# A change to a kernel

A Trainium2 kernel in raw Bass. Each change is traced through the code before it is run; then its result is given, and at the end why.

## The inputs

From the reference program:

~~~python
kernel_name = 'mk_decoder_preln_d1_seqx_r4_e64f81'
~~~

The reference program's inputs, by name, type and shape:

~~~text
x: float32 [8, 256, 512]
ctx_2048: float32 [8, 256, 512]
L0_attn_Wq: float32 [512, 512]
L0_attn_Wk: float32 [512, 128]
L0_attn_Wv: float32 [512, 128]
L0_attn_Wo: float32 [512, 512]
L0_xattn_ssm_kernel: float32 [32, 512]
L0_xattn_D: float32 [32]
L0_ffn_w_gate: float32 [2048, 512]
L0_ffn_w_up: float32 [2048, 512]
L0_ffn_w_down: float32 [512, 2048]
L0_ffn_subln_weight: float32 [2048]
~~~

## The kernel

This version passes the check below. Parts that the changes do not touch are left out, as marked.

~~~python
from contextlib import ExitStack
import concourse.bass as bass
from concourse import mybir
ALU = mybir.AluOpType
ACT = mybir.ActivationFunctionType
AX = mybir.AxisListType
BF16 = mybir.dt.bfloat16
F32 = mybir.dt.float32
F32R = mybir.dt.float32r
I32 = mybir.dt.int32
P = 128
B, T, C = 8, 256, 512
TT = T // P
CK = C // P
HKV, G, DH = 4, 4, 32
HQ = HKV * G
NV = TT * HKV
H2, HD = 32, 8
L = C
LB = L // P
PAIRS = HD * (HD + 1) // 2
WIDE = 64
# ... lines 23 to 27 left out
NT = B * TT
WCH = 12
PIECES = WCH * FF // C
EARLY = 9
# ... lines 32 to 36 left out
        self.sem, self.per = sem, per
    def at(self, turn, n):
        return turn * self.per + n
def wait(eng, signal, turn, n):
    eng.wait_ge(signal.sem, signal.at(turn, n))
# ... lines 42 to 47 left out
def attention(nc, ctx, m, x, xt, ctxt, wq, wv, wo, ssm, dskip, wall, krows):
    def sb(name, shape, dt=F32):
        return ctx.enter_context(nc.sbuf_tensor(name, shape, dt))
    def sig(name, per=1):
        return Signal(ctx.enter_context(nc.semaphore(name)), per)
    NH = HKV + HQ
    wq_s, wv_s, wo_s = sb("wq_s", [P, CK, C]), sb("wv_s", [P, CK, P]), sb("wo_s", [P, CK, C])
# ... lines 55 to 57 left out
    ve1, rs1, ve4, rs4 = (sb(n, [P, TT]) for n in ("ve1", "rs1", "ve4", "rs4"))
    sso, ve3, ro = (sb(n, [P, TT]) for n in ("sso", "ve3", "ro"))
    xn2 = sb("xn2", [P, TT, C])
    sq = sb("sq", [P, TT, NH * DH])
    rqk = sb("rqk", [P, TT, NH])
    kscale = sb("kscale", [P, NV])
    xt_first, xt_s = m.qo[:, :, 0, :], m.qo[:, :, B - 1, :]
    qn, vn = sb("qn", [P, TT, C]), sb("vn", [P, TT, P])
    qpart = [m.kv[r].rearrange("p l n -> p (l n)")[:, 0:G * T] for r in range(2)]
    qx = sb("qx", [P, HKV, G * T])
    kparts = sb("kparts", [P, NV, 2, 2, DH])
    kx = sb("kx", [P, HKV, T])
    vo = sb("vo", [P, TT, P])
    pt = m.big.rearrange("p (s k n) -> p s k n", s=TT, k=HKV)
    pts = sb("pts", [P, 6, C])
# ... lines 73 to 75 left out
    wsum, wrec = sb("wsum", [P, 3]), sb("wrec", [P, 3])
    kp, dk = sb("kp", [H2, KROW]), sb("dk", [H2, 1])
    wst = m.wst
    SB, MB, OB, TB = m.ps[:, 0:2, :], m.ps[:, 2:4, :], m.ps[:, 4:6, :], m.ps[:, 6:8, :]
    norms = TB[:, 1, :].rearrange("p (a t n) -> p a t n", t=TT, n=P // 2)
    ssq, ve2, gr, nt = (norms[:, a, :, 0:NH] for a in range(4))
    value_bank, weight_bank = (OB[:, 0, :], SB[:, 1, :]), (OB[:, 1, :], SB[:, 0, :])
    d_wv, d_wq, d_wo, d_x0, d_x1, d_x = (sig(n) for n in ("d_wv", "d_wq", "d_wo", "d_x0", "d_x1", "d_x"))
    d_xt0, d_xt = sig("d_xt0"), sig("d_xt", 16)
    c_xsum, c_xc = sig("c_xsum"), sig("c_xc", CK)
    c_wqsum, c_wvsum, c_wq, c_wv = (sig(n) for n in ("c_wqsum", "c_wvsum", "c_wq", "c_wv"))
    d_k, d_kp = sig("d_k"), sig("d_kp")
    d_qx = [sig(f"d_qx{kv}", 4 * 16) for kv in range(HKV)]
    c_ident, c_half, c_ones, c_pad, c_kp = (sig(n) for n in ("c_ident", "c_half", "c_ones", "c_pad", "c_kp"))
    s_bn1, s_mv1, s_ve1, s_ev1, s_rs1 = sig("s_bn1", 2), sig("s_mv1", 2), sig("s_ve1"), sig("s_ev1"), sig("s_rs1")
    s_q, s_v, s_ps = sig("s_q", 2), sig("s_v"), sig("s_ps", 2 * HKV)
# ... lines 92 to 94 left out
    s_sc, s_e, s_vo, s_den, s_pv = sig("s_sc", 16), sig("s_e", 16), sig("s_vo"), sig("s_den", 2), sig("s_pv", 2)
    s_rd, s_y, s_wo = sig("s_rd", 3), sig("s_y", 3), sig("s_wo", 2)
    s_sso, s_ve3, s_ro, s_x1 = sig("s_sso", 2), sig("s_ve3"), sig("s_ro"), sig("s_x1", 2)
    s_bn2, s_mv2, s_ve4, s_rs4, s_xn2 = sig("s_bn2", 2), sig("s_mv2", 2), sig("s_ve4"), sig("s_rs4"), sig("s_xn2", 2)
    s_q2t, s_q2e = sig("s_q2t", 2), sig("s_q2e", 2)
# ... lines 100 to 107 stand in the diff
        def next_rows(i):
            wait(sp, s_q, i, 2)
            sp.dma_start(xt_s, xt[bass.ds(i + 1, 1)].rearrange("o p k t -> (o p) k t")).then_inc(d_xt.sem, 16)
        def spread_q(i):
            wait(sp, s_qhi, i, 2)
            wait(sp, s_qlo, i, 2)
            for kv in range(HKV):
                for row in range(4):
                    sp.dma_start(qx[row * DH:(row + 1) * DH, kv, :], qpart[row % 2][kv * DH:(kv + 1) * DH, :]
                                 ).then_inc(d_qx[kv].sem, 16)
# ... lines 118 to 139 left out
        with sp.Fori(2, B - 1) as i:
# ... lines 141 to 149 left out
        spread_q(B - 1)
# ... lines 151 to 155 left out
        for r in range(2):
            sp.wait_ge(m.s_kv.sem, r + 1)
            load_context(sp, m, ctxt, 2 + r, r)
    @block.tensor
    def _(pe):
        def column_sums(bank, w, done):
            for k in range(CK):
                mm = pe.matmul(bank, m.ones[:], w[:, k, :], start=(k == 0), stop=(k == CK - 1))
            mm.then_inc(done.sem, 1)
        def v(i, t, rows=xt_s):
            if t == 0 and rows is xt_s:
                wait(pe, d_xt, i - 1, 16)
                wait(pe, s_qhi, i - 1, 1)
                wait(pe, s_qlo, i - 1, 1)
            for k in range(CK):
                mm = pe.matmul(TB[:, 0, t * P:(t + 1) * P], rows[:, k, t * P:(t + 1) * P], wv_s[:, k, :],
                               start=(k == 0), stop=(k == CK - 1))
            if t == TT - 1:
                mm.then_inc(s_v.sem, 1)
        def q(i, t, k, rows=xt_s):
            mm = pe.matmul(MB[:, t, :], rows[:, k, t * P:(t + 1) * P], wq_s[:, k, :],
                           start=(k == 0), stop=(k == CK - 1))
            if k == CK - 1:
                mm.then_inc(s_q.sem, 1)
        def q_transpose(i, after=True):
            wait(pe, s_klo, i, 1)
            for t in range(TT):
                wait(pe, s_qn, i, t + 1)
                if after and t == 0:
                    wait(pe, s_q2e, i - 2, 1)
                for k in range(CK):
                    mm = pe.transpose(TB[:, t, k * P:(k + 1) * P], qn[:, t, k * P:(k + 1) * P], m.ident[:])
                mm.then_inc(s_qt.sem, 1)
        def k_transpose(i):
            for kv in range(HKV):
                for t in range(TT):
                    mm = pe.transpose(MB[:, kv // 2, (kv % 2 * TT + t) * P:(kv % 2 * TT + t + 1) * P],
# ... lines 193 to 201 stand in the diff
            if n >= 2:
# ... lines 203 to 230 stand in the diff
                    wait(pe, s_x1, i - 1, 1)
            for kv in range(HKV):
                mm = pe.matmul(value_bank[gp][kv * DH:(kv + 1) * DH, :], vo[:, s, kv * DH:(kv + 1) * DH],
                               pt[:, s, kv, gp * C:(gp + 1) * C], start=(s == 0), stop=(s == TT - 1))
            if s == TT - 1:
                mm.then_inc(s_pv.sem, 1)
        def project(i, k):
            wait(pe, s_y, i, max(k, 1))
            for t in range(TT):
                mm = pe.matmul(OB[:, t, :], yt[:, k, t * P:(t + 1) * P], wo_s[:, k, :],
# ... lines 241 to 256 stand in the diff
            scores(i, 12)
            sum_values(i, 0, 0, has_prev)
            scores(i, 13)
# ... lines 260 to 284 stand in the diff
        column_sums(OB[:, 0, 0:T], xt_first, c_xsum)
        pe.wait_ge(d_wv.sem, 16)
        pe.wait_ge(c_xc.sem, CK)
        for t in range(TT):
            v(0, t, rows=xt_first)
        pe.wait_ge(d_wq.sem, 16)
        for n in range(TT * CK):
            q(0, n // CK, n % CK, rows=xt_first)
# ... lines 293 to 295 left out
        q_transpose(0, after=False)
        k_transpose(0)
        pe.wait_ge(c_wv.sem, 1)
        pe.wait_ge(c_wq.sem, CK)
        turn(0, has_prev=False)
# ... lines 301 to 314 stand in the diff
        def k_square(i):
            wait(act, s_v, i, 1)
            act.activation(sq[:, :, 0:P], v.rearrange("p (t n) -> p t n", t=TT), ACT.Square).then_inc(s_sq.sem, 1)
        def k_high(i):
            act.copy(kparts[:, :, 0, :, :].bitcast(F32R),
                     v.rearrange("p (n d) -> p n d", d=DH)[:, :, None, :].broadcast_to([P, NV, 2, DH])
                     ).then_inc(s_khi.sem, 1)
        def v_copy(i, first=False):
            if not first:
                wait(act, s_vo, i - 1, 1)
            act.copy(vn.rearrange("p t n -> p (t n)"), v).then_inc(s_vn.sem, 1)
        def q_square(i, t):
            wait(act, s_q, i, t + 1)
            act.activation(sq[:, t, P:P + C], MB[:, t, :], ACT.Square).then_inc(s_sq.sem, 1)
        def qk_out(i, sums=False):
            def q_high(t):
                wait(act, s_qt, i, t + 1)
                act.copy(qpart[0].rearrange("p (g t) -> p g t", g=G)[:, :, t * P:(t + 1) * P].bitcast(F32R),
                         TB[:, t, :].rearrange("p (k t) -> p k t", k=CK)).then_inc(s_qhi.sem, 1)
            q_high(0)
            q_high(1)
            if sums:
                weight_sums(i - 1, 1)
            for h in range(2):
# ... lines 339 to 356 stand in the diff
                if t == 0 and has_prev:
                    wait(act, s_sso, i - 1, 2)
                elif t == 1:
                    wait(act, s_sso, i, 1)
                act.activation(osq, OB[:, t, :], ACT.Square, accum_out=sso[:, t:t + 1]
                               ).then_inc(s_sso.sem, 1)
        def weight_sums(i, r):
            act.wait_ge(d_ws[r].sem, i * 16)
            act.activation(wst[:, r, :], wst[:, r, :], ACT.Abs,
                           accum_out=m.wabs[:, bass.ds((i - 1) * 2 + r, 1)]).then_inc(s_abs.sem, 1)
        def turn(i, has_prev=True, has_next=True):
            for n in range(3):
                exponential(i, n)
            if has_next:
                if has_prev:
                    wait(act, s_sso, i - 1, 2)
                k_square(i + 1)
            exponential(i, 3)
            if has_next:
                k_high(i + 1)
            exponential(i, 4)
            if has_next:
                v_copy(i + 1)
            for n in range(5, 8):
                exponential(i, n)
            if has_next:
                q_square(i + 1, 0)
            for n in range(8, 11):
                exponential(i, n)
            if has_next:
                q_square(i + 1, 1)
            for n in range(11, 16):
                exponential(i, n)
            if has_prev:
                q2_out(i - 1, 0)
            if has_next and has_prev:
                weight_sums(i, 0)
            if has_next:
                qk_out(i + 1, sums=has_prev)
            if has_prev:
                q2_out(i - 1, 1)
            project(i, has_prev)
        k_square(0)
        k_high(0)
        v_copy(0, first=True)
        for t in range(TT):
            q_square(0, t)
        qk_out(0)
        turn(0, has_prev=False)
# ... lines 406 to 414 stand in the diff
            return m.x[:, bass.ds(t * B + i, 1), :].rearrange("p o c -> p (o c)")
        def layer_norm_stats(i, stats, mv, ve, bn, agg, var):
            apart(dve)
            for t in range(TT):
# ... lines 419 to 425 left out
        def rows_var(i, first=False):
            if not first:
# ... lines 428 to 433 left out
        def k_low(i):
            wait(dve, s_khi, i, 1)
            wait(dve, s_vn, i, 1)
            nc.vector.tensor_tensor(kparts[:, :, 1, :, :].bitcast(F32R),
                                    TB[:, 0, 0:TT * P].rearrange("p (n d) -> p n d", d=DH)[:, :, None, :]
                                    .broadcast_to([P, NV, 2, DH]),
                                    kparts[:, :, 0, :, :], ALU.subtract).then_inc(s_klo.sem, 1)
        def qk_sums(i, t, after=False):
            wait(dve, s_sq, i, t + 2)
            if after:
                wait(dve, s_q2e, i - 3, 2)
            nc.vector.tensor_reduce(ssq[:, t, :], sq[:, t, :].rearrange("p (n d) -> p n d", d=DH),
                                    AX.X, ALU.add).then_inc(s_ssq.sem, 1)
        def qk_norms(i):
            wait(dve, s_ssq, i, 2)
            wait(dve, s_ev1, i, 1)
            nc.vector.scalar_tensor_tensor(ve2, ssq, 1.0 / DH, spread(ev1[:], NH), ALU.mult, ALU.add
                                           ).then_inc(s_ve2.sem, 1)
            wait(dve, s_ve2, i, 1)
            nc.vector.tensor_scalar(nt.bitcast(I32), ve2.bitcast(I32), 1, None, ALU.logical_shift_right
                                    ).then_inc(s_nr.sem, 1)
            wait(dve, s_nr, i, 1)
            nc.vector.tensor_scalar(rqk[:].bitcast(I32), nt.bitcast(I32), -1.0, RSQRT_GUESS, ALU.mult, ALU.add
                                    ).then_inc(s_nr.sem, 1)
            for k in range(3):
                wait(dve, s_nr, i, 3 * k + 2)
                nc.vector.tensor_tensor(gr, ve2, rqk[:], ALU.mult).then_inc(s_nr.sem, 1)
                wait(dve, s_nr, i, 3 * k + 3)
                nc.vector.scalar_tensor_tensor(nt, gr, -0.5, rqk[:], ALU.mult, ALU.mult).then_inc(s_nr.sem, 1)
                wait(dve, s_nr, i, 3 * k + 4)
                nc.vector.scalar_tensor_tensor(rqk[:], nt, 1.5, rqk[:], ALU.add, ALU.mult).then_inc(s_nr.sem, 1)
        def q_normalise(i):
            wait(dve, s_nr, i, 11)
            for t in range(TT):
                nc.vector.tensor_tensor(qn[:, t, :].rearrange("p (h d) -> p h d", d=DH),
                                        MB[:, t, :].rearrange("p (h d) -> p h d", d=DH),
                                        spread(rqk[:, t, HKV:NH], DH), ALU.mult
                                        ).then_inc(s_qn.sem, 1)
        def k_scales(i, first=False):
            if not first:
                wait(dve, s_e, i - 1, 16)
            nc.vector.tensor_scalar(kscale.rearrange("p (t k) -> p t k", t=TT), rqk[:, :, 0:HKV], 1.0, None, ALU.mult).then_inc(s_ks.sem, 1)
        def q_low(i):
            for t in range(TT):
                low, high = (qp.rearrange("p (g t) -> p g t", g=G)[:, :, t * P:(t + 1) * P]
                             for qp in (qpart[1], qpart[0]))
                wait(dve, s_qhi, i, t + 1)
                nc.vector.tensor_tensor(low.bitcast(F32R), TB[:, t, :].rearrange("p (k t) -> p k t", k=CK), high,
                                        ALU.subtract).then_inc(s_qlo.sem, 1)
        y = yt.rearrange("p g t -> p (g t)")
        pieces = ((0, 0, C), (1, 0, C // 2), (1, C // 2, C))
        def invert_sums(i, n):
            gp, a, b = pieces[n]
            wait(dve, s_den, i, gp + 1)
            nc.vector.reciprocal(y[:, gp * C + a:gp * C + b], weight_bank[gp][:, a:b]).then_inc(s_rd.sem, 1)
        def outputs(i, n):
            gp, a, b = pieces[n]
            wait(dve, s_pv, i, gp + 1)
            wait(dve, s_rd, i, n + 1)
            nc.vector.tensor_tensor(y[:, gp * C + a:gp * C + b], value_bank[gp][:, a:b], y[:, gp * C + a:gp * C + b],
                                    ALU.mult).then_inc(s_y.sem, 1)
        def residual(i):
            wait(dve, s_sso, i, 2)
            nc.vector.tensor_scalar(ve3[:], sso[:], 1.0 / C, RMS_EPS, ALU.mult, ALU.add).then_inc(s_ve3.sem, 1)
            wait(dve, s_ro, i, 1)
            for t in range(TT):
                nc.vector.scalar_tensor_tensor(row(i, t), OB[:, t, :], ro[:, t:t + 1], row(i, t),
                                               ALU.mult, ALU.add).then_inc(s_x1.sem, 1)
            wait(dve, s_x1, i, 2)
            layer_norm_stats(i, stats2, mv2, ve4, s_bn2, s_mv2, s_ve4)
        def residual_norm(i):
            wait(dve, s_rs4, i, 1)
            for t in range(TT):
                nc.vector.tensor_scalar(xn2[:, t, :], row(i, t), mv2[:, t, 0:1], rs4[:, t:t + 1],
                                        ALU.subtract, ALU.mult).then_inc(s_xn2.sem, 1)
        def weight_sums():
            dve.wait_ge(s_abs.sem, WCH)
            nc.vector.tensor_reduce(wsum[:], m.wabs.rearrange("p (w k) -> p w k", w=3), AX.X, ALU.add
                                    ).then_inc(c_sum.sem, 1)
        def weight_means():
            dve.wait_ge(c_tot.sem, 1)
            nc.vector.tensor_scalar(m.wmean[:], MB[:, 0, 0:3], 1.0 / (FF * C), Q_EPS, ALU.mult, ALU.max
                                    ).then_inc(c_mean.sem, 1)
            dve.wait_ge(c_mean.sem, 1)
# ... lines 518 to 549 stand in the diff
        nc.vector.memset(m.ones[:], 1.0).then_inc(c_ones.sem, 1)
        nc.vector.memset(m.magic[:, 0:1], MAGIC).then_inc(c_ones.sem, 1)
        nc.vector.memset(m.magic[:, 1:2], -MAGIC).then_inc(c_ones.sem, 1)
        nc.vector.memset(kp[:, 0:P - 1], 0.0).then_inc(c_pad.sem, 1)
        nc.vector.memset(kp[:, P - 1 + L:KROW], 0.0).then_inc(c_pad.sem, 1)
        for k in range(CK):
            centre(xt_first[:, k, :], OB[:, 0, 0:T], c_xsum, c_xc)
        dve.wait_ge(d_x0.sem, 16)
        rows_var(0, first=True)
        k_low(0)
        for t in range(TT):
            qk_sums(0, t)
        qk_norms(0)
        q_normalise(0)
        k_scales(0, first=True)
        q_low(0)
        centre(wv_s[:], SB[:, 1:2, 0:P].broadcast_to([P, CK, P]), c_wvsum, c_wv)
        for k in range(CK):
# ... lines 568 to 570 left out
        dve.wait_ge(d_k.sem, 32)
        nc.vector.tensor_tensor(kp[:, P - 1:P], kp[:, P - 1:P], dk[:], ALU.add).then_inc(c_kp.sem, 1)
        dve.wait_ge(d_x.sem, TT * 16)
        turn(0, has_prev=False, older=False)
        turn(1, older=False)
# ... lines 576 to 582 stand in the diff
    def _(pool):
        def power(out, var, signal_in, signal_out, i):
            wait(pool, signal_in, i, 1)
            nc.gpsimd.tensor_tensor(out[:], var[:], half[:], ALU.pow).then_inc(signal_out.sem, 1)
        def values(i, first=False):
            wait(pool, s_vn, i, 1)
            if not first:
                wait(pool, s_pv, i - 1, 2)
# ... lines 591 to 598 stand in the diff
            elif n == 0 and has_prev:
                wait(pool, s_den, i - 1, 2)
            nc.gpsimd.tensor_tensor(pts[:, n % 6, :], pt[:, 0, kv, gp * C:(gp + 1) * C],
                                    pt[:, 1, kv, gp * C:(gp + 1) * C], ALU.add).then_inc(s_ps.sem, 1)
        def turn(i, has_prev=True, has_next=True):
            if has_prev:
                power(ro, ve3, s_ve3, s_ro, i - 1)
            add_weights(i, 0, has_prev)
            if has_prev:
                power(rs4, ve4, s_ve4, s_rs4, i - 1)
            for n in range(1, 2 * HKV):
                add_weights(i, n, has_prev)
            if has_next:
                power(rs1, ve1, s_ve1, s_rs1, i + 1)
                values(i + 1)
        nc.gpsimd.memset(m.ident[:], 0.0).then_inc(c_ident.sem, 1)
        pool.wait_ge(c_ident.sem, 1)
        nc.gpsimd.affine_select(out=m.ident[:], in_=m.ident[:], compare_op=ALU.not_equal, fill=1.0, base=0,
                                pattern=[[-1, P]], channel_multiplier=1).then_inc(c_ident.sem, 1)
        pool.wait_ge(c_half.sem, 1)
        power(rs1, ve1, s_ve1, s_rs1, 0)
        values(0, first=True)
        turn(0, has_prev=False)
# ... lines 622 to 628 stand in the diff
            context_products(nc, m, r, 0).then_inc(m.s_kv.sem, 1)
        power(ro, ve3, s_ve3, s_ro, B - 1)
        power(rs4, ve4, s_ve4, s_rs4, B - 1)
def load_toeplitz(eng, m, krows, h, r):
    eng.dma_start(m.toep[r][:], bass.AP(krows.tensor, h * KROW, [[1, P], [1, L]])).then_inc(m.d_toep[r].sem, 16)
# ... lines 634 to 638 left out
def context_products(nc, m, r, first):
    c, kv = m.ctx[r][:], m.kv[r].rearrange("p l (b s) -> p (l b) s", s=PAIRS)
    n = HD // 2 - first
    whole = nc.gpsimd.tensor_tensor(window(kv, first, (PAIRS, LB * B), (1, n), (HD // 2, HD)),
                                    window(c, 0, (CW, LB * B), (0, n), (1, HD)),
                                    window(c, first, (CW, LB * B), (1, n), (1, HD)), ALU.mult)
    if first == 0:
        whole.then_inc(m.s_sq.sem, 1)
    return nc.gpsimd.tensor_tensor(kv[:, :, HD * HD // 2:PAIRS], c[:, :, 0:HD // 2], c[:, :, HD // 2:HD], ALU.mult)
def convolutions(pe, m, r, blocks=range(LB)):
    for lb in blocks:
        for d in range(lb + 1):
            mm = pe.matmul(m.ps[:, LB * r + lb, :].rearrange("p (b s) -> p b s", s=WIDE)[:, :, 0:PAIRS],
                           m.toep[r][:, d * P:(d + 1) * P],
                           m.kv[r][:, lb - d, :].rearrange("p (b s) -> p b s", s=PAIRS),
                           start=(d == 0), stop=(d == lb))
    return mm
def convolve(nc, ctx, m, ctxt, wall, krows):
    def sb(name, shape, dt=F32):
        return ctx.enter_context(nc.sbuf_tensor(name, shape, dt))
    def sig(name, per=1):
        return Signal(ctx.enter_context(nc.semaphore(name)), per)
    NB = LB * B
# ... lines 662 to 690 left out
    def sync(sp):
        def toeplitz(i, r):
            sp.wait_ge(m.s_conv.sem, 2 * i + r - 1)
            load_toeplitz(sp, m, krows, 2 * i + r, r)
        def context(i, r):
            sp.wait_ge(m.s_kv.sem, 2 * i + r - 1)
            sp.wait_ge(s_sq.sem, 2 * i + r - 1)
            load_context(sp, m, ctxt, 2 * i + r, r)
        def weights(i, s, first=False):
            if not first:
# ... lines 701 to 717 stand in the diff
        def multiply_shifted(h, r, first=False):
            pool.wait_ge(s_ys.sem, h + 1)
            pool.wait_ge(s_qd.sem, h + 1)
            if not first:
                pool.wait_ge(s_red.sem, h - 1)
# ... lines 723 to 726 left out
        def turn(i, r, first=False):
            h = 2 * i + r
            pool.wait_ge(m.s_conv.sem, h - 1)
            pool.wait_ge(m.d_ctx[r].sem, 16 * (i + 1))
            context_products(nc, m, r, 1).then_inc(m.s_kv.sem, 1)
            multiply_shifted(h - 2, r, first)
        for r in range(2):
            turn(1, r, first=True)
        with pool.Fori(2, EARLY) as i:
# ... lines 736 to 738 left out
    def tensor(pe):
        def ready(h, r, heads_loaded):
            pe.wait_ge(m.d_toep[r].sem, heads_loaded * 16)
            pe.wait_ge(m.s_kv.sem, h + 1)
            pe.wait_ge(s_sq.sem, h + 1)
        def conv(i, r):
# ... lines 745 to 752 stand in the diff
        return ready, conv
    def scalar(act):
        def empty(h, r, first=False):
            act.wait_ge(m.s_conv.sem, h + 1)
            if not first:
# ... lines 758 to 761 left out
        def squares(h, r, loads):
            act.wait_ge(m.d_ctx[r].sem, loads * 16)
            act.activation(window(m.kv[r].rearrange("p l n -> p (l n)"), 0, (PAIRS, NB), (H, HD)),
                           m.ctx[r][:, :, 0:HD], ACT.Square).then_inc(s_sq.sem, 1)
        def double(h, r, first=False):
            if not first:
# ... lines 768 to 781 left out
        def turn(i, first=False):
            for r in range(2):
                empty(2 * i + r, r, first)
                squares(2 * i + r + 2, r, i + 2)
                ternary(i, 2 * r)
                double(2 * i + r + 2, r)
                if r == 0:
                    ternary(i, 1)
        for r in range(2):
            double(r, r, first=True)
        turn(0, first=True)
        with act.Fori(1, PR - 1) as i:
# ... lines 794 to 799 left out
    def vector(dve):
# ... lines 801 to 803 left out
        with dve.Fori(1, EARLY) as i:
# ... lines 805 to 809 left out
def ffn(nc, ctx, m, g, out, multiply, add_up):
    def sb(name, shape, dt=F32):
        return ctx.enter_context(nc.sbuf_tensor(name, shape, dt))
    def two(name, shape, dt=F32):
        return [sb(f"{name}{r}", shape, dt) for r in range(2)]
    def sig(name, per=1):
        return Signal(ctx.enter_context(nc.semaphore("f_" + name)), per)
    IC = FF // C
    FK = FF // P
# ... lines 819 to 821 left out
    toep, kv0, kv1 = m.toep, m.kv[0].rearrange("p l n -> p (l n)"), m.kv[1].rearrange("p l n -> p (l n)")
# ... lines 823 to 829 left out
    xqt = two("xqt", [P, CK, P], BF16)
    rl, r2 = ([kv[:, r * C:(r + 1) * C] for r in range(2)] for kv in (kv0, kv1))
# ... lines 832 to 842 left out
    GB, UB, TB, DB = m.ps[:, 0:2, :], m.ps[:, 2:4, :], m.ps[:, 4, :], m.ps[:, 7, :]
# ... lines 844 to 860 left out
    def schedule(turn, fori):
        turn(0, 0, after=False, last=False, more=False)
        turn(1, 1, last=False)
        turn(2, 0, pair=1, final_first=False)
        turn(3, 1, pair=1)
        turn(4, 0, pair=2)
        turn(5, 1, pair=2, stores=1)
# ... lines 868 to 871 left out
        turn(NT - 1, 1, pair=NT // 2 - 1, stores=NT // 2 - 2, rows=False, more=False)
    def gain_at(n):
        return m.wst[:, (n + IC - 1) % IC, :]
    def sync(sp, conv_turn, toeplitz, weights):
# ... lines 876 to 878 left out
        def place(t, half=0):
            sp.dma_start(conv_part[:], qo[:, :, bass.ds(t * T - half * (B * T - P), P)]).then_inc(d_place.sem, 16)
# ... lines 881 to 891 left out
        def turn_rows(t, r, first=False):
            if not first:
# ... lines 894 to 899 left out
        for i in range(EARLY, H2 // 2 - 1):
            conv_turn(i)
            if i == 12:
                turn_rows(0, 0, first=True)
        toeplitz(H2 // 2 - 1, 0)
        turn_rows(1, 1, first=True)
        toeplitz(H2 // 2 - 1, 1)
# ... lines 907 to 925 left out
        place_next(B, 1)
# ... lines 927 to 929 left out
        with sp.Fori(3, 5) as i:
# ... lines 931 to 951 left out
    def tensor(pe, ready, conv):
        def turn_conv_part(t, part=conv_part, bank=TB):
            if part is conv_part:
                wait(pe, d_place, t - 2, 16)
                wait(pe, s_x2, t - 1, 1)
            for k in range(LB):
                mm = pe.transpose(bank[:, k * P:(k + 1) * P], part[:, k, :], m.ident[:])
            mm.then_inc(s_turned.sem, 1)
        def down(t, r, turned, first=False):
            pe.wait_ge(d_a8t[r].sem, turned * 16)
            if first:
# ... lines 963 to 965 left out
            for k in range(FK):
                mm = pe.matmul(DB, act8t[r][:, k, :], down_w[:, k, :], start=(k == 0), stop=(k == FK - 1))
            mm.then_inc(s_dn.sem, 1)
        def turn(t, r, after=True, last=True, rows=True, more=True, pair=0, stores=0, final_first=True):
            pe.wait_ge(d_xqt[r].sem, (pair + 1) * 16)
            for n in range(IC):
                if n >= 2:
                    wait(pe, s_a, t, n - 1)
                elif after:
                    wait(pe, s_a, t - 1, n + 3)
                for bank, wt, s in ((GB, gate_w, s_g), (UB, up_w, s_u)):
                    for k in range(CK):
                        mm = pe.matmul(bank[:, n % 2, :], xqt[r][:, k, :], wt[:, k, n * C:(n + 1) * C],
                                       start=(k == 0), stop=(k == CK - 1))
                    mm.then_inc(s.sem, 1)
                if n == (0 if after else 1) and rows:
                    if not after:
                        pe.wait_ge(m.s_z1.sem, H2)
                    turn_conv_part(t + 2)
            if last:
                down(t - 2, r, pair, first=not final_first)
        for h in range(2 * EARLY, H2):
# ... lines 988 to 990 left out
            t = HEAD_TURNED.index(h)
# ... lines 992 to 994 left out
            ready(h, h % 2, h // 2 + 1)
            convolutions(pe, m, h % 2, (3, 2, 0))
            wait(pe, s_x2, t, 1)
            convolutions(pe, m, h % 2, (1,)).then_inc(m.s_conv.sem, 1)
        pe.wait_ge(m.s_z1.sem, H2 - 1)
        pe.wait_ge(m.s_tern.sem, PIECES * 2 // 3)
        schedule(turn, pe.Fori)
        for t in (NT - 2, NT - 1):
            down(t, t % 2, NT // 2)
    def scalar(act, ternary):
# ... lines 1005 to 1009 left out
        def square(t, n, after=True):
# ... lines 1011 to 1013 left out
            elif after:
# ... lines 1015 to 1024 left out
        def turn(t, r, after=True, last=True, rows=True, more=True, pair=0, stores=0, final_first=True):
            relu(t, 0)
            if after and not last:
                rows_scaled(t + 1)
            if after:
                square(t - 1, 3)
            relu(t, 1)
            if more and last:
                rows_scaled(t + 1)
            if not after:
                square(t, 0, after)
                ternary(H2 // 2 - 1, 2)
            relu(t, 2)
            if after:
                square(t, 0)
            square(t, 1)
            relu(t, 3)
            if after:
                quantise(t - 1, 1 - r)
            square(t, 2)
# ... lines 1045 to 1047 left out
    def vector(dve):
        def row(t):
            return m.x[:, bass.ds(t, 1), :].rearrange("p o c -> p (o c)")
        def rows_x2(t, bank=TB):
            wait(dve, s_turned, t, 1)
            nc.vector.tensor_tensor(row(t), bank, row(t), ALU.add).then_inc(s_x2.sem, 1)
# ... lines 1054 to 1119 left out
        def chunk(t, n, after=True):
# ... lines 1121 to 1160 left out
        def turn(t, r, after=True, last=True, rows=True, more=True, pair=0, stores=0, final_first=True):
# ... lines 1162 to 1215 left out
    def gpsimd(pool, conv_turn, multiply_shifted):
        def power(out, var, ready, done, t):
            wait(pool, ready, t, 1)
            nc.gpsimd.tensor_tensor(out[:], var[:], half[:], ALU.pow).then_inc(done.sem, 1)
# ... lines 1220 to 1223 left out
        def integers(t, r, after=True):
# ... lines 1225 to 1235 left out
        def turn(t, r, after=True, last=True, rows=True, more=True, pair=0, stores=0, final_first=True):
# ... lines 1237 to 1270 left out
def decoder_layer(nc, x, xt, ctxt, wq, wv, wo, ssm, dskip, wall, g, out):
    krows = nc.dram_tensor("krows", (H2, KROW), F32, kind="Internal").ap()
    with ExitStack() as ctx:
        def sb(name, shape, dt=F32):
            return ctx.enter_context(nc.sbuf_tensor(name, shape, dt))
# ... lines 1276 to 1279 left out
        m.ident, m.ones = sb("ident", [P, P]), sb("ones", [P, P])
        m.magic = sb("magic", [P, 2])
        m.wabs, m.wscale, m.wmean = sb("wabs", [P, WCH]), sb("wscale", [P, PIECES]), sb("wmean", [P, 3])
        m.ps = ctx.enter_context(nc.psum_tensor("ps", [P, 8, 512], F32))
        m.toep = [sb(f"toep{r}", [P, L]) for r in range(2)]
        m.kv = [sb(f"kv{r}", [P, LB, B * PAIRS]) for r in range(2)]
        m.ctx = [sb(f"ctx{r}", [P, LB * B, CW]) for r in range(2)]
        m.d_ctx = [Signal(ctx.enter_context(nc.semaphore(f"d_ctx{r}")), 16) for r in range(2)]
        m.d_toep = [Signal(ctx.enter_context(nc.semaphore(f"d_toep{r}")), 16) for r in range(2)]
        m.s_kv, m.s_sq, m.s_conv = (Signal(ctx.enter_context(nc.semaphore(n)), 1) for n in ("s_kv", "s_csq", "s_conv"))
# ... lines 1290 to 1299 left out
        def _(sp):
            ffn_sync(sp, *conv_sync(sp))
        @block.tensor
        def _(pe):
            ffn_tensor(pe, *conv_tensor(pe))
        @block.scalar
        def _(act):
            ffn_scalar(act, conv_scalar(act))
        @block.vector
        def _(dve):
# ... lines 1310 to 1312 left out
        def _(pool):
# ... lines 1314 to 1340 left out
~~~

## The check

Each version is built for the chip and then run in the instruction-level simulator with its race detector on. The run must end, and the outputs must be finite and agree with the reference within bounds. A version can fail by a data race, a semaphore race, a deadlock, NaN or inf, wrong values, a read of memory that it has not written, or a refusal by the build. The simulator fills memory that was never written with NaN and refuses most reads of bytes that still belong to an earlier tile.

## Change 1, to the kernel above

~~~diff
--- before.py
+++ after.py
@@ -100,8 +100,14 @@
     d_ws = [sig("d_ws0"), sig("d_ws1")]
     s_abs = sig("s_abs", 2)
     c_sum, c_tot, c_mean, c_scale = (sig(n) for n in ("c_sum", "c_tot", "c_mean", "c_scale"))
-    def score(n):
+    LAST_PAIRS = ((0, 0), (1, 0), (2, 0), (0, 1), (3, 0), (1, 1), (2, 1), (3, 1))
+    def score(n, last=False):
+        if last:
+            kv, gp = LAST_PAIRS[n // 2]
+            return kv, n % 2, gp
         return n // 2 % HKV, n % 2, n // (2 * HKV)
+    def sum_slot(gp, kv, last=False):
+        return (LAST_PAIRS.index((kv, gp)) if last else gp * HKV + kv) % 6
     block = ctx.enter_context(nc.Block())
     @block.sync
     def _(sp):
@@ -193,9 +199,9 @@
                                       kparts[:, t * HKV + kv, :, :, :].rearrange("p a b d -> p (a b d)"), m.ident[:])
                 if kv % 2 == 1:
                     mm.then_inc(s_kt.sem, 1)
-        def scores(i, n):
-            kv, s, gp = score(n)
-            if n < 2 * HKV and s == 0:
+        def scores(i, n, last=False):
+            kv, s, gp = score(n, last)
+            if gp == 0 and s == 0:
                 wait(pe, d_qx[kv], i, 4 * 16)
             if n in (0, HKV):
                 wait(pe, s_kx, i, kv // 2 + 1)
@@ -203,28 +209,31 @@
                 wait(pe, s_e, i, n - 1)
             pe.matmul(SB[:, n % 2, :], kx[:, kv, s * P:(s + 1) * P].bitcast(F32R),
                       qx[:, kv, gp * C:(gp + 1) * C].bitcast(F32R), start=True, stop=True).then_inc(s_sc.sem, 1)
-        def q2_transpose(i, t, has_next=True):
+        def q2_transpose(i, t, has_next=True, bank=TB):
             wait(pe, s_xn2, i, t + 1)
-            if has_next and t == 0:
+            if bank is OB:
+                wait(pe, s_x1, i, 2)
+            elif has_next and t == 0:
                 wait(pe, s_klo, i + 2, 1)
             elif has_next:
                 wait(pe, s_qlo, i + 2, 2)
             else:
                 wait(pe, s_q2e, i - 1, t + 1)
             for k in range(CK):
-                mm = pe.transpose(TB[:, t, k * P:(k + 1) * P], xn2[:, t, k * P:(k + 1) * P], m.ident[:])
+                mm = pe.transpose(bank[:, t, k * P:(k + 1) * P], xn2[:, t, k * P:(k + 1) * P], m.ident[:])
             mm.then_inc(s_q2t.sem, 1)
-        def sum_weights(i, gp, has_prev):
-            wait(pe, s_ps, i, HKV * (gp + 1))
+        def sum_weights(i, gp, has_prev, last=False):
+            wait(pe, s_ps, i, 5 if last and gp == 0 else HKV * (gp + 1))
             if gp == 0 and has_prev:
                 wait(pe, s_x1, i - 1, 2)
             for kv in range(HKV):
-                mm = pe.matmul(weight_bank[gp][kv * DH:(kv + 1) * DH, :], m.ones[:, 0:DH], pts[:, (gp * HKV + kv) % 6, :],
+                mm = pe.matmul(weight_bank[gp][kv * DH:(kv + 1) * DH, :], m.ones[:, 0:DH],
+                               pts[:, sum_slot(gp, kv, last), :],
                                start=True, stop=True)
             mm.then_inc(s_den.sem, 1)
-        def sum_values(i, gp, s, has_prev):
+        def sum_values(i, gp, s, has_prev, last=False):
             if s == 0:
-                wait(pe, s_e, i, 2 * HKV * (gp + 1))
+                wait(pe, s_e, i, 10 if last and gp == 0 else 2 * HKV * (gp + 1))
             if s == 0 and gp == 0:
                 wait(pe, s_vo, i, 1)
                 if has_prev:
@@ -241,16 +250,14 @@
                                start=(k == 0), stop=(k == CK - 1))
                 if k == CK - 1:
                     mm.then_inc(s_wo.sem, 1)
-        def turn(i, has_prev=True, has_next=True):
+        def turn(i, has_prev=True):
             scores(i, 0)
             scores(i, 1)
             for t in range(TT):
-                if has_next:
-                    v(i + 1, t)
+                v(i + 1, t)
                 scores(i, 2 + t)
             for n in range(TT * CK):
-                if has_next:
-                    q(i + 1, n // CK, n % CK)
+                q(i + 1, n // CK, n % CK)
                 if n == 6:
                     sum_weights(i, 0, has_prev)
                 scores(i, 4 + n)
@@ -260,25 +267,41 @@
             sum_values(i, 0, 1, has_prev)
             scores(i, 14)
             if has_prev:
-                q2_transpose(i - 1, 0, has_next)
+                q2_transpose(i - 1, 0)
             scores(i, 15)
             for s in range(TT):
                 sum_values(i, 1, s, has_prev)
             sum_weights(i, 1, has_prev)
-            if has_next:
-                q_transpose(i + 1, after=has_prev)
+            q_transpose(i + 1, after=has_prev)
             if not has_prev:
                 pe.wait_ge(d_wo.sem, 16)
             for k in range(2):
                 project(i, k)
-            if has_next:
-                k_transpose(i + 1)
-            else:
-                pe.wait_ge(c_sum.sem, 1)
-                pe.matmul(MB[:, 0, 0:3], m.ones[:], wsum[:], start=True, stop=True).then_inc(c_tot.sem, 1)
+            k_transpose(i + 1)
             if has_prev:
-                q2_transpose(i - 1, 1, has_next)
+                q2_transpose(i - 1, 1)
             for k in range(2, CK):
+                project(i, k)
+        def last_turn():
+            i = B - 1
+            for n in range(11):
+                scores(i, n, True)
+            sum_values(i, 0, 0, True, True)
+            scores(i, 11, True)
+            sum_values(i, 0, 1, True, True)
+            scores(i, 12, True)
+            sum_weights(i, 0, True, True)
+            scores(i, 13, True)
+            q2_transpose(i - 1, 0, False)
+            scores(i, 14, True)
+            pe.wait_ge(c_sum.sem, 1)
+            pe.matmul(MB[:, 0, 0:3], m.ones[:], wsum[:], start=True, stop=True).then_inc(c_tot.sem, 1)
+            scores(i, 15, True)
+            for s in range(TT):
+                sum_values(i, 1, s, True, True)
+            sum_weights(i, 1, True, True)
+            q2_transpose(i - 1, 1, False)
+            for k in range(CK):
                 project(i, k)
         pe.wait_ge(c_ones.sem, 1)
         pe.wait_ge(d_xt0.sem, 16)
@@ -301,14 +324,17 @@
         with pe.Fori(1, B - 2) as i:
             turn(i)
         turn(B - 2)
-        turn(B - 1, has_next=False)
+        last_turn()
         pe.wait_ge(m.d_toep[0].sem, 16)
         pe.wait_ge(m.s_kv.sem, 1)
         pe.wait_ge(c_mean.sem, 1)
         convolutions(pe, m, 0).then_inc(m.s_conv.sem, 1)
+        pe.wait_ge(m.d_toep[1].sem, 16)
+        pe.wait_ge(m.s_kv.sem, 2)
+        wait(pe, s_q2e, B - 2, 2)
+        convolutions(pe, m, 1, (2, 3))
         for t in range(TT):
-            wait(pe, s_q2e, B - 2, t + 1)
-            q2_transpose(B - 1, t, has_next=False)
+            q2_transpose(B - 1, t, bank=OB)
     @block.scalar
     def _(act):
         v = TB[:, 0, 0:TT * P]
@@ -339,18 +365,18 @@
                 wait(act, s_kt, i, h + 1)
                 act.copy(kx[:, 2 * h:2 * h + 2, :].rearrange("p k t -> p (k t)").bitcast(F32R), MB[:, h, :]
                          ).then_inc(s_kx.sem, 1)
-        def exponential(i, n):
-            kv, s, gp = score(n)
+        def exponential(i, n, last=False):
+            kv, s, gp = score(n, last)
             if n == 0:
                 wait(act, s_ks, i, 1)
             wait(act, s_sc, i, n + 1)
             c = s * HKV + kv
             act.activation(pt[:, s, kv, gp * C:(gp + 1) * C], SB[:, n % 2, :],
                            ACT.Exp, scale=kscale[:, c:c + 1]).then_inc(s_e.sem, 1)
-        def q2_out(i, t):
+        def q2_out(i, t, bank=TB):
             wait(act, s_q2t, i, t + 1)
             act.copy(m.qo.rearrange("p l b n -> p l (b n)")[:, :, bass.ds(i * T + t * P, P)],
-                     TB[:, t, :].rearrange("p (k t) -> p k t", k=CK)).then_inc(s_q2e.sem, 1)
+                     bank[:, t, :].rearrange("p (k t) -> p k t", k=CK)).then_inc(s_q2e.sem, 1)
         def project(i, has_prev):
             for t in range(TT):
                 wait(act, s_wo, i, t + 1)
@@ -406,9 +432,13 @@
         with act.Fori(1, B - 2) as i:
             turn(i)
         turn(B - 2)
-        turn(B - 1, has_next=False)
+        for n in range(2 * NV):
+            exponential(B - 1, n, True)
         for t in range(TT):
-            q2_out(B - 1, t)
+            q2_out(B - 2, t)
+        project(B - 1, True)
+        for t in range(TT):
+            q2_out(B - 1, t, OB)
     @block.vector
     def _(dve):
         def row(i, t):
@@ -518,32 +548,32 @@
             nc.vector.reciprocal(wrec[:], m.wmean[:]).then_inc(c_scale.sem, 1)
             dve.wait_ge(c_scale.sem, 1)
             nc.vector.tensor_copy(m.wscale.rearrange("p (w k) -> p w k", w=3), spread(wrec[:], PIECES // 3))
-        def turn(i, has_prev=True, has_next=True, more=True, older=True):
+        def last_turn():
+            residual(B - 2)
+            residual_norm(B - 2)
+            weight_sums()
+            for n in range(3):
+                invert_sums(B - 1, n)
+                outputs(B - 1, n)
+                if n == 0:
+                    weight_means()
+        def turn(i, has_prev=True, more=True, older=True):
             if has_prev:
                 residual(i - 1)
-            if has_next:
-                k_low(i + 1)
+            k_low(i + 1)
             if has_prev:
                 residual_norm(i - 1)
-            if has_next:
-                qk_sums(i + 1, 0, after=older)
-                invert_sums(i, 0)
-                qk_sums(i + 1, 1)
-                qk_norms(i + 1)
-                q_normalise(i + 1)
-            else:
-                weight_sums()
-                invert_sums(i, 0)
+            qk_sums(i + 1, 0, after=older)
+            invert_sums(i, 0)
+            qk_sums(i + 1, 1)
+            qk_norms(i + 1)
+            q_normalise(i + 1)
             outputs(i, 0)
-            if has_next:
-                q_low(i + 1)
+            q_low(i + 1)
             for n in (1, 2):
                 invert_sums(i, n)
                 outputs(i, n)
-            if has_next:
-                k_scales(i + 1)
-            else:
-                weight_means()
+            k_scales(i + 1)
             if more:
                 rows_var(i + 2)
         nc.vector.memset(half[:], -0.5).then_inc(c_half.sem, 1)
@@ -576,7 +606,7 @@
         with dve.Fori(2, B - 2) as i:
             turn(i)
         turn(B - 2, more=False)
-        turn(B - 1, has_next=False, more=False)
+        last_turn()
         residual(B - 1)
         residual_norm(B - 1)
     @block.gpsimd
@@ -591,8 +621,8 @@
             wait(pool, s_rs1, i, 1)
             apart(pool)
             nc.gpsimd.tensor_tensor(vo[:], vn[:], spread(rs1[:], P), ALU.mult).then_inc(s_vo.sem, 1)
-        def add_weights(i, n, has_prev):
-            gp, kv = n // HKV, n % HKV
+        def add_weights(i, n, has_prev, last=False):
+            kv, _, gp = score(2 * n, last)
             wait(pool, s_e, i, 2 * (n + 1))
             if n == 6:
                 wait(pool, s_den, i, 1)
@@ -622,7 +652,11 @@
         with pool.Fori(1, B - 2) as i:
             turn(i)
         turn(B - 2)
-        turn(B - 1, has_next=False)
+        power(ro, ve3, s_ve3, s_ro, B - 2)
+        for n in range(2 * HKV):
+            add_weights(B - 1, n, True, True)
+            if n == 2:
+                power(rs4, ve4, s_ve4, s_rs4, B - 2)
         wait(pool, s_sc, B - 1, 16)
         for r in range(2):
             pool.wait_ge(m.d_ctx[r].sem, 16)
@@ -701,17 +735,20 @@
                 sp.wait_ge(s_tern.sem, 3 * i + s - 2)
             sp.dma_start(wst[:, s, :], wall[bass.ds(3 * i + s, 1)].rearrange("o p n -> (o p) n")
                          ).then_inc(d_wc[s].sem, 16)
-        def turn(i):
-            toeplitz(i, 0)
+        def turn(i, first=False):
+            if not first:
+                toeplitz(i, 0)
             context(i + 1, 0)
             toeplitz(i, 1)
             weights(i, 0)
             weights(i, 1)
             context(i + 1, 1)
             weights(i, 2)
+        toeplitz(1, 0)
         for s in range(3):
             weights(0, s, first=True)
-        with sp.Fori(1, EARLY) as i:
+        turn(1, first=True)
+        with sp.Fori(2, EARLY) as i:
             turn(i)
         return turn, toeplitz, weights
     def gpsimd(pool):
@@ -745,8 +782,7 @@
             pe.wait_ge(s_z1.sem, 2 * i + r - 1)
             ready(2 * i + r, r, i + 1)
             convolutions(pe, m, r).then_inc(m.s_conv.sem, 1)
-        ready(1, 1, 1)
-        convolutions(pe, m, 1).then_inc(m.s_conv.sem, 1)
+        convolutions(pe, m, 1, (0, 1)).then_inc(m.s_conv.sem, 1)
         with pe.Fori(1, EARLY) as i:
             for r in range(2):
                 conv(i, r)
~~~

### Trace

1. The diff in order.
- `LAST_PAIRS`, `score(n, last)` and `sum_slot` add a second (kv, gp) order and a pts slot map.
- `scores` takes `last`, and its d_qx test becomes `gp == 0 and s == 0`.
- `q2_transpose` takes a bank. `sum_weights` and `sum_values` get early thresholds (s_ps 5, s_e 10).
- PE `turn` loses `has_next`; PE `last_turn` is new.
- The PE tail adds blocks 2 and 3 of head 1 (banks 6, 7 = TB), and the last q2 transposes go to OB (banks 4, 5).
- ACT: `exponential` and `q2_out` are parametrised, and the tail is unrolled.
- DVE: `last_turn` places `weight_means` after piece 0. Pool: the last turn is unrolled, with rs4 after n=2.
- Convolution block: SP hoists `toeplitz(1, 0)`; PE drops `ready(1, 1, 1)` and issues only blocks (0, 1) of head 1.

2. Order of the last scores. Pairs 0 to 7 are (0,0),(1,0),(2,0),(0,1),(3,0),(1,1),(2,1),(3,1). `n in (0, HKV)` gives n=0 with kv=0, so s_kx 1, and n=4 with kv=2, so s_kx 2; kv=1 shares half 0 and kv=3 shares half 1. The d_qx waits fall at n=0 (kv 0), n=2 (kv 1), n=4 (kv 2) and n=8 (kv 3). Pair 3 at n=6 is kv 0, gp 1, and d_qx[0] covers the whole qx row, since each DMA copies all G*T columns. For ordinary turns gp == 0 means n < 8, so the new test is the old one. Each kx and qx read has its wait.

3. Do the early thresholds cover what they sum? s_e 10 covers n=0..9, which is pairs 0 to 4, and those contain all four gp-0 pairs with both s. s_ps 5 covers `add_weights` n=0..4, the same pairs. For gp 1 the thresholds stay 16 and 8. `add_weights` takes kv and gp from `score(2 * n, last)`, so it agrees with the exponentials. All of pt that is read has been written.

4. pts slots. Pool writes slot n % 6: pairs 6 and 7 reuse slots 0 and 1, which hold (0,0) and (1,0). `sum_slot` gives gp 0 slots 0,1,2,4 and gp 1 slots 3,5,0,1. Overwriting slots 0 and 1 is held by `if n == 6: wait(pool, s_den, i, 1)`, raised after the gp-0 weight sum. Pair 3's slot 3 and pair 5's slot 5 are not reused. The first write waits s_den (B-2, 2). No slot is lost early.

5. PE banks in the last turn. `value_bank` is (OB0, SB1) and `weight_bank` is (OB1, SB0). The value sum now precedes the weight sum: it waits s_x1 (B-2, 1) and writes OB0, while DVE may still read OB1; these are different banks. The weight sum waits s_x1 2 before OB1. gp 1 into SB1 and SB0 follows s_e 16, so the exponentials have finished reading both. The projects overwrite OB only after s_y 1, which follows the DVE reads of OB0 and OB1 for piece 0. No bank has two unordered users.

6. Can the last turn block? PE after scores 10 needs s_e 10, s_vo (B-1) and s_x1 (B-2). DVE `residual(B - 2)` needs s_ro, which pool raises before its first add. After n=2, pool's rs4 needs s_ve4 from that same residual, and n=2 needs only s_e 6. PE's q2 transpose 0 needs xn2, hence rs4. Then `pe.wait_ge(c_sum.sem, 1)` needs DVE `weight_sums`, issued directly after `residual_norm` and needing s_abs 12: two ACT sums for each of turns 1 to 6, all before the last exponentials. Pool n=6 needs s_den 1, which comes after scores 12 and needs only n=4. The chain has no cycle.

7. DVE `weight_means` waits c_tot after outputs(0). PE raises c_tot between scores 14 and 15, and its path there needs nothing of DVE later than `weight_sums`. The matmul writes MB0, whose last readers are the kx copies covered by s_kx at n=0. Later `convolutions(pe, m, 0)` writes MB0 after `c_mean`, raised by the DVE instruction that reads it. SB0 and SB1 are free by then because project k=3 waits s_y 3.

8. TB in the last turn. Transpose (B-2, 0) takes the final branch and waits s_q2e (B-3, 1); (B-2, 1) waits s_q2e (B-3, 2). The q halves of B-1 were also in TB; their low parts are covered by s_qlo (B-1, 2), which PE waited for in turn B-2 before transpose (B-3, 1). No v or norms work for a later turn exists. xn2 is rewritten by `residual_norm(B - 1)`, which follows the s_wo of projects placed after both transposes of B-2. That order holds through the TensorE rule that matmuls complete in order, as the Trainium skill states on its page "TensorE: Matmul & The Clock Gate".

9. Blocks 2 and 3 of head 1 write banks 6 and 7, which is TB. `wait(pe, s_q2e, B - 2, 2)` covers both ACT reads. Operands: toep[1] by d_toep[1] 16 and kv[1] by s_kv 2. The removed `ready` also waited s_sq 2, raised by `whole` in `context_products`. Does s_kv 2 imply it? The second product is later on the same queue, and the Trainium skill calls GPSIMD strict FIFO per Q7 core; an instruction completes only when all eight cores have. So the second's completion covers the first. kv[1] held qpart[1]; pool waits s_sc 16, behind the d_qx waits, so the spreading DMAs have finished.

10. Is toep[1]'s first load issued inside the attention block? The SP lines 151 to 155 are left out. The convolution's SP code, fully printed for its loads, begins with head 2, so head 1's load lies earlier. Pool's products need ctx[1], and s_sc 16 precedes PE's new waits; neither depends on PE work after them. ACT reaches `q2_out(B - 2)` before `project(B - 1)`, so s_q2e arrives.

11. The last transposes into OB. `wait(pe, s_x1, i, 2)` follows both residual reads of OB, which themselves follow ACT's squares by s_sso 2. ACT's q2_out on OB0 and PE's write of OB1 are in different banks. SBUF operands and the fp32 transpose are unchanged in kind.

12. The convolution block starts with `convolutions(pe, m, 1, (0, 1))` and no wait, writing banks 4 and 5, which ACT may have just read in q2_out(B-1). What orders them? The lines that close the blocks are left out. The earlier version wrote banks 6 and 7 after `ready(1, 1, 1)` alone, whose three semaphores say nothing of ACT's last TB reads; it passes with the race detector on, which shows that the block boundary itself orders engines. The same boundary orders OB.

13. s_conv reaches 2 only with blocks 0 and 1, and PE completes in order, so blocks 2 and 3 are done then too. ACT `empty(1, 1)` waits s_conv 2, and SP `toeplitz(1, 1)` waits s_conv 2 before overwriting toep[1].

14. SP: `toeplitz(1, 0)` waits s_conv 1, met in attention, then loads toep[0] to count 32, which PE's conv(1, 0) expects. `turn(1, first=True)` skips only that load, and `Fori(2, EARLY)` covers 2 to 8. Callers with one argument keep `first=False`. Removed `has_next` parameters have no remaining PE or DVE callers.

15. Weighing: no fault found. The riskiest new access is blocks 0 and 1 written to OB after the last q2_out, closed by the block boundary; next is the early TB write, closed by `wait(pe, s_q2e, B - 2, 2)`. The forecast is that the version passes; the remaining doubt lies in the left-out lines.

Verdict before the run: it passes the check (chance of passing: 90 in 100).

### Result

The version passed the check. It also gave the right result on a Trainium2 chip.

## Why change 1 passed

A near version failed with a data race:

~~~text
PsumBankConflict: PSUM bank conflict (core 0): PE WRITE(ps) and the earlier DVE READ(ps) both use PSUM bank 5, partitions 0-31, and nothing orders them: the earlier instruction is DVE instruction #340 and engine PE is only synchronized with DVE instructions through #339.
Prior Instruction I-1742 : DVE Reciprocal wait:S[s_den]>=15 out=[dt.float32@yt_set+256:[[1024, 128], [1, 256]]] in=[dt.float32@ps_set+2816:[[4096, 128], [1, 256]]]  update:S[s_rd]++1
[cut]
~~~

From that version to this one:

~~~diff
--- before.py
+++ after.py
@@ -244,6 +244,6 @@
             if s == TT - 1:
                 mm.then_inc(s_pv.sem, 1)
-        def project(i, k, last=False):
-            wait(pe, s_y, i, k + 1 if last else max(k, 1))
+        def project(i, k):
+            wait(pe, s_y, i, max(k, 1))
             for t in range(TT):
                 mm = pe.matmul(OB[:, t, :], yt[:, k, t * P:(t + 1) * P], wo_s[:, k, :],
@@ -303,5 +303,5 @@
             q2_transpose(i - 1, 1, False)
             for k in range(CK):
-                project(i, k, True)
+                project(i, k)
         pe.wait_ge(c_ones.sem, 1)
         pe.wait_ge(d_xt0.sem, 16)
@@ -329,5 +329,4 @@
         pe.wait_ge(m.s_kv.sem, 1)
         pe.wait_ge(c_mean.sem, 1)
-        wait(pe, s_y, B - 1, 4)
         convolutions(pe, m, 0).then_inc(m.s_conv.sem, 1)
         pe.wait_ge(m.d_toep[1].sem, 16)
@@ -514,10 +513,9 @@
         y = yt.rearrange("p g t -> p (g t)")
         pieces = ((0, 0, C), (1, 0, C // 2), (1, C // 2, C))
-        last_pieces = ((0, 0, C // 2), (0, C // 2, C), (1, 0, C // 2), (1, C // 2, C))
-        def invert_sums(i, n, pieces=pieces):
+        def invert_sums(i, n):
             gp, a, b = pieces[n]
             wait(dve, s_den, i, gp + 1)
             nc.vector.reciprocal(y[:, gp * C + a:gp * C + b], weight_bank[gp][:, a:b]).then_inc(s_rd.sem, 1)
-        def outputs(i, n, pieces=pieces):
+        def outputs(i, n):
             gp, a, b = pieces[n]
             wait(dve, s_pv, i, gp + 1)
@@ -555,8 +553,8 @@
             residual_norm(B - 2)
             weight_sums()
-            for n in range(4):
-                invert_sums(B - 1, n, last_pieces)
-                outputs(B - 1, n, last_pieces)
-                if n == 1:
+            for n in range(3):
+                invert_sums(B - 1, n)
+                outputs(B - 1, n)
+                if n == 0:
                     weight_means()
         def turn(i, has_prev=True, more=True, older=True):
~~~

The place most easily broken is the last `project`, which writes OB (banks 4 and 5) where piece 0 is still read: `value_bank[0]` is OB0 and `weight_bank[0]` is OB1. The line that keeps it right is `wait(pe, s_y, i, max(k, 1))`, together with `pieces = ((0, 0, C), (1, 0, C // 2), (1, C // 2, C))`. Piece 0 spans all 512 columns, so the turn's first s_y count comes after every DVE read of the gp-0 sums in both banks.

The near version split piece 0 through `last_pieces`, whose first entry is `(0, 0, C // 2)`, and waited `k + 1 if last`. Project k=0 could then start after half of it. The message names DVE Reciprocal waiting `S[s_den]>=15` (7 * 2 + 1, gp 0) and reading ps offset 2816 = 5 * 512 + 256: the second half of bank 5. PE is synchronised only through #339, one instruction earlier.

The rule comes from the message, and the PSUM skill page agrees: two engines may not use one bank and quadrant at once, whatever the columns. Here k=2 waits s_y 2 and k=3 waits s_y 3, matching the pieces holding those y columns.

The trace in hindsight. The forecast was right. Step 5 decided it: projects write OB "only after s_y 1, which follows the DVE reads of OB0 and OB1 for piece 0", the very order the near version lost. 

Step 15 ranked the block boundary and the early TB write as riskiest, not this wait. Step 10 (head 1's Toeplitz load) rested on left-out SP lines. Step 12 inferred the block boundary's ordering from the earlier version's pass, with the closing lines left out. The result settles both doubts as far as the simulator goes; the chip run shows a right result, not the ordering.

To carry over. When a change re-cuts the pieces behind a semaphore that also frees a PSUM bank, check that the count the bank's next writer waits for (here the first) still follows every read of the whole bank, not only the columns the next matmul takes as operand.
